# Tower head split into seven half-bank pieces spread over the units of the next chunk

A Trainium2 kernel in raw Bass, reviewed for correctness before it was run.

## The reference

~~~python
import numpy as np
import jax
import jax.numpy as jnp
def _softmax(x, axis=-1):
    return jax.nn.softmax(x, axis=axis)
def _gelu(x):
    return jax.nn.gelu(x, approximate=True)
def _silu(x):
    return jax.nn.silu(x)
def _sigmoid(x):
    return jax.nn.sigmoid(x)
def _layernorm(x, axis=-1, eps=1e-05):
    m = jnp.mean(x, axis=axis, keepdims=True)
    v = jnp.var(x, axis=axis, keepdims=True)
    return (x - m) / jnp.sqrt(v + eps)
def _scatter_add(tgt, idx, src, axis=0):
    return tgt.at[idx].add(src)
def _segment_sum(src, seg, n):
    return jax.ops.segment_sum(src, seg, n)
kernel_name = 'mk_dlrm_tower_d1_rec_r8_5de726'
def setup_inputs(seed: int=0):
    np.random.seed(seed)
    _w = jnp.asarray
    def _rec_inputs():
        import jax
        import jax.numpy as jnp
        _tk = jax.random.key(seed)
        dense_ctx = jax.random.normal(jax.random.fold_in(_tk, 190), (1024, 16), jnp.float32)
        ids = jnp.stack([jax.random.randint(jax.random.fold_in(_tk, 200 + f), (1024,), 0, v, jnp.int32) for f, v in enumerate([125000, 125000, 12500, 1250, 1000, 1000, 12500, 1000, 1250, 1250, 125000, 12500, 1250, 1000, 12500, 1250, 1250, 1250, 1000, 1250, 1250, 1250, 1250, 1000, 1000, 1000, 1250, 12500, 12500, 1250, 12500, 1250])], axis=1)
        tbl_0 = 0.05 * jax.random.normal(jax.random.fold_in(_tk, 500 + 0), (125000, 64), jnp.float32)
        tbl_1 = 0.05 * jax.random.normal(jax.random.fold_in(_tk, 500 + 1), (125000, 64), jnp.float32)
        tbl_2 = 0.05 * jax.random.normal(jax.random.fold_in(_tk, 500 + 2), (12500, 64), jnp.float32)
        tbl_3 = 0.05 * jax.random.normal(jax.random.fold_in(_tk, 500 + 3), (1250, 64), jnp.float32)
        tbl_4 = 0.05 * jax.random.normal(jax.random.fold_in(_tk, 500 + 4), (1000, 64), jnp.float32)
        tbl_5 = 0.05 * jax.random.normal(jax.random.fold_in(_tk, 500 + 5), (1000, 64), jnp.float32)
        tbl_6 = 0.05 * jax.random.normal(jax.random.fold_in(_tk, 500 + 6), (12500, 64), jnp.float32)
        tbl_7 = 0.05 * jax.random.normal(jax.random.fold_in(_tk, 500 + 7), (1000, 64), jnp.float32)
        tbl_8 = 0.05 * jax.random.normal(jax.random.fold_in(_tk, 500 + 8), (1250, 64), jnp.float32)
        tbl_9 = 0.05 * jax.random.normal(jax.random.fold_in(_tk, 500 + 9), (1250, 64), jnp.float32)
        tbl_10 = 0.05 * jax.random.normal(jax.random.fold_in(_tk, 500 + 10), (125000, 64), jnp.float32)
        tbl_11 = 0.05 * jax.random.normal(jax.random.fold_in(_tk, 500 + 11), (12500, 64), jnp.float32)
        tbl_12 = 0.05 * jax.random.normal(jax.random.fold_in(_tk, 500 + 12), (1250, 64), jnp.float32)
        tbl_13 = 0.05 * jax.random.normal(jax.random.fold_in(_tk, 500 + 13), (1000, 64), jnp.float32)
        tbl_14 = 0.05 * jax.random.normal(jax.random.fold_in(_tk, 500 + 14), (12500, 64), jnp.float32)
        tbl_15 = 0.05 * jax.random.normal(jax.random.fold_in(_tk, 500 + 15), (1250, 64), jnp.float32)
        tbl_16 = 0.05 * jax.random.normal(jax.random.fold_in(_tk, 500 + 16), (1250, 64), jnp.float32)
        tbl_17 = 0.05 * jax.random.normal(jax.random.fold_in(_tk, 500 + 17), (1250, 64), jnp.float32)
        tbl_18 = 0.05 * jax.random.normal(jax.random.fold_in(_tk, 500 + 18), (1000, 64), jnp.float32)
        tbl_19 = 0.05 * jax.random.normal(jax.random.fold_in(_tk, 500 + 19), (1250, 64), jnp.float32)
        tbl_20 = 0.05 * jax.random.normal(jax.random.fold_in(_tk, 500 + 20), (1250, 64), jnp.float32)
        tbl_21 = 0.05 * jax.random.normal(jax.random.fold_in(_tk, 500 + 21), (1250, 64), jnp.float32)
        tbl_22 = 0.05 * jax.random.normal(jax.random.fold_in(_tk, 500 + 22), (1250, 64), jnp.float32)
        tbl_23 = 0.05 * jax.random.normal(jax.random.fold_in(_tk, 500 + 23), (1000, 64), jnp.float32)
        tbl_24 = 0.05 * jax.random.normal(jax.random.fold_in(_tk, 500 + 24), (1000, 64), jnp.float32)
        tbl_25 = 0.05 * jax.random.normal(jax.random.fold_in(_tk, 500 + 25), (1000, 64), jnp.float32)
        tbl_26 = 0.05 * jax.random.normal(jax.random.fold_in(_tk, 500 + 26), (1250, 64), jnp.float32)
        tbl_27 = 0.05 * jax.random.normal(jax.random.fold_in(_tk, 500 + 27), (12500, 64), jnp.float32)
        tbl_28 = 0.05 * jax.random.normal(jax.random.fold_in(_tk, 500 + 28), (12500, 64), jnp.float32)
        tbl_29 = 0.05 * jax.random.normal(jax.random.fold_in(_tk, 500 + 29), (1250, 64), jnp.float32)
        tbl_30 = 0.05 * jax.random.normal(jax.random.fold_in(_tk, 500 + 30), (12500, 64), jnp.float32)
        tbl_31 = 0.05 * jax.random.normal(jax.random.fold_in(_tk, 500 + 31), (1250, 64), jnp.float32)
        _rk = jax.random.fold_in(_tk, 7)
        W_top1 = 0.0441942 * jax.random.normal(jax.random.fold_in(_tk, 801), (512, 512), jnp.float32)
        W_top2 = 0.0441942 * jax.random.normal(jax.random.fold_in(_tk, 802), (512, 256), jnp.float32)
        W_top3 = 0.0625 * jax.random.normal(jax.random.fold_in(_tk, 803), (256, 1), jnp.float32)
        b_top1 = jnp.zeros((512,), jnp.float32)
        b_top2 = jnp.zeros((256,), jnp.float32)
        return (dense_ctx, ids, tbl_0, tbl_1, tbl_2, tbl_3, tbl_4, tbl_5, tbl_6, tbl_7, tbl_8, tbl_9, tbl_10, tbl_11, tbl_12, tbl_13, tbl_14, tbl_15, tbl_16, tbl_17, tbl_18, tbl_19, tbl_20, tbl_21, tbl_22, tbl_23, tbl_24, tbl_25, tbl_26, tbl_27, tbl_28, tbl_29, tbl_30, tbl_31, W_top1, b_top1, W_top2, b_top2, W_top3)
    dense_ctx, ids, tbl_0, tbl_1, tbl_2, tbl_3, tbl_4, tbl_5, tbl_6, tbl_7, tbl_8, tbl_9, tbl_10, tbl_11, tbl_12, tbl_13, tbl_14, tbl_15, tbl_16, tbl_17, tbl_18, tbl_19, tbl_20, tbl_21, tbl_22, tbl_23, tbl_24, tbl_25, tbl_26, tbl_27, tbl_28, tbl_29, tbl_30, tbl_31, W_top1, b_top1, W_top2, b_top2, W_top3 = _rec_inputs()
    def _L0_rec_setup():
        import jax, jax.numpy as jnp
        import numpy as np
        B = 256
        NUM_FIELDS = 32
        EMBED = 64
        P = NUM_FIELDS * (NUM_FIELDS - 1) // 2
        _ROW, _COL = np.triu_indices(NUM_FIELDS, k=1)
        ROW_IDX = jnp.asarray(_ROW, dtype=jnp.int32)
        COL_IDX = jnp.asarray(_COL, dtype=jnp.int32)
        key = jax.random.key(seed)
        k1, k2 = jax.random.split(key)
        emb_inputs = jax.random.normal(k1, (B, NUM_FIELDS, EMBED), dtype=jnp.float32)
        fan_in = P * EMBED
        fan_out = EMBED
        std = float(np.sqrt(2.0 / (fan_in + fan_out)))
        kernel = jax.random.normal(k2, (EMBED, P, EMBED), dtype=jnp.float32) * std
        return {'emb_inputs': emb_inputs, 'kernel': kernel}
    _L0_rec_all = _L0_rec_setup()
    _L0_rec_in = {k: v for k, v in _L0_rec_all.items() if k in ('kernel',)}
    del _L0_rec_all
    return {'dense_ctx': dense_ctx, 'ids': ids, 'tbl_0': tbl_0, 'tbl_1': tbl_1, 'tbl_2': tbl_2, 'tbl_3': tbl_3, 'tbl_4': tbl_4, 'tbl_5': tbl_5, 'tbl_6': tbl_6, 'tbl_7': tbl_7, 'tbl_8': tbl_8, 'tbl_9': tbl_9, 'tbl_10': tbl_10, 'tbl_11': tbl_11, 'tbl_12': tbl_12, 'tbl_13': tbl_13, 'tbl_14': tbl_14, 'tbl_15': tbl_15, 'tbl_16': tbl_16, 'tbl_17': tbl_17, 'tbl_18': tbl_18, 'tbl_19': tbl_19, 'tbl_20': tbl_20, 'tbl_21': tbl_21, 'tbl_22': tbl_22, 'tbl_23': tbl_23, 'tbl_24': tbl_24, 'tbl_25': tbl_25, 'tbl_26': tbl_26, 'tbl_27': tbl_27, 'tbl_28': tbl_28, 'tbl_29': tbl_29, 'tbl_30': tbl_30, 'tbl_31': tbl_31, 'W_top1': W_top1, 'b_top1': b_top1, 'W_top2': W_top2, 'b_top2': b_top2, 'W_top3': W_top3, 'L0_rec_kernel': _L0_rec_in['kernel']}
def reference(dense_ctx, ids, tbl_0, tbl_1, tbl_2, tbl_3, tbl_4, tbl_5, tbl_6, tbl_7, tbl_8, tbl_9, tbl_10, tbl_11, tbl_12, tbl_13, tbl_14, tbl_15, tbl_16, tbl_17, tbl_18, tbl_19, tbl_20, tbl_21, tbl_22, tbl_23, tbl_24, tbl_25, tbl_26, tbl_27, tbl_28, tbl_29, tbl_30, tbl_31, W_top1, b_top1, W_top2, b_top2, W_top3, L0_rec_kernel):
    import jax
    import jax.numpy as jnp
    def _L0_rec_ref(emb_inputs, kernel):
        import jax, jax.numpy as jnp
        import numpy as np
        B = 256
        NUM_FIELDS = 32
        EMBED = 64
        P = NUM_FIELDS * (NUM_FIELDS - 1) // 2
        _ROW, _COL = np.triu_indices(NUM_FIELDS, k=1)
        ROW_IDX = jnp.asarray(_ROW, dtype=jnp.int32)
        COL_IDX = jnp.asarray(_COL, dtype=jnp.int32)
        p = emb_inputs[:, ROW_IDX]
        q = emb_inputs[:, COL_IDX]
        return jnp.einsum('bne,hne,bnh->bn', p, kernel, q)
    e = jnp.stack([tbl_0[ids[:, 0]], tbl_1[ids[:, 1]], tbl_2[ids[:, 2]], tbl_3[ids[:, 3]], tbl_4[ids[:, 4]], tbl_5[ids[:, 5]], tbl_6[ids[:, 6]], tbl_7[ids[:, 7]], tbl_8[ids[:, 8]], tbl_9[ids[:, 9]], tbl_10[ids[:, 10]], tbl_11[ids[:, 11]], tbl_12[ids[:, 12]], tbl_13[ids[:, 13]], tbl_14[ids[:, 14]], tbl_15[ids[:, 15]], tbl_16[ids[:, 16]], tbl_17[ids[:, 17]], tbl_18[ids[:, 18]], tbl_19[ids[:, 19]], tbl_20[ids[:, 20]], tbl_21[ids[:, 21]], tbl_22[ids[:, 22]], tbl_23[ids[:, 23]], tbl_24[ids[:, 24]], tbl_25[ids[:, 25]], tbl_26[ids[:, 26]], tbl_27[ids[:, 27]], tbl_28[ids[:, 28]], tbl_29[ids[:, 29]], tbl_30[ids[:, 30]], tbl_31[ids[:, 31]]], axis=1)
    z = _L0_rec_ref(e, L0_rec_kernel)
    z = z.reshape(z.shape[0], -1)
    h = jnp.concatenate([z, dense_ctx], axis=1)
    h = jnp.maximum(h @ W_top1 + b_top1, 0.0)
    h = jnp.maximum(h @ W_top2 + b_top2, 0.0)
    y = h @ W_top3
    return y
_drawn_inputs = setup_inputs
def setup_inputs(seed=0):
    import zlib
    import numpy as np
    out = dict(_drawn_inputs(seed))
    spreads = {'b_top1': (0.0, 0.1), 'b_top2': (0.0, 0.1)}
    factors = {'tbl_0': 8.0,
     'tbl_1': 8.0,
     'tbl_2': 8.0,
     'tbl_3': 8.0,
     'tbl_4': 8.0,
     'tbl_5': 8.0,
     'tbl_6': 8.0,
     'tbl_7': 8.0,
     'tbl_8': 8.0,
     'tbl_9': 8.0,
     'tbl_10': 8.0,
     'tbl_11': 8.0,
     'tbl_12': 8.0,
     'tbl_13': 8.0,
     'tbl_14': 8.0,
     'tbl_15': 8.0,
     'tbl_16': 8.0,
     'tbl_17': 8.0,
     'tbl_18': 8.0,
     'tbl_19': 8.0,
     'tbl_20': 8.0,
     'tbl_21': 8.0,
     'tbl_22': 8.0,
     'tbl_23': 8.0,
     'tbl_24': 8.0,
     'tbl_25': 8.0,
     'tbl_26': 8.0,
     'tbl_27': 8.0,
     'tbl_28': 8.0,
     'tbl_29': 8.0,
     'tbl_30': 8.0,
     'tbl_31': 8.0,
     'L0_rec_kernel': 8.0}
    for name, (base, spread) in spreads.items():
        noise = np.random.default_rng([zlib.crc32(name.encode()), seed]).standard_normal(out[name].shape)
        drawn = base * np.exp(spread * noise) if base else spread * noise
        out[name] = jnp.asarray(drawn.astype(out[name].dtype))
    for name, factor in factors.items():
        out[name] = (out[name] * factor).astype(out[name].dtype)
    return out
~~~

## The kernel before

This version passed the check below.

~~~python
from contextlib import ExitStack
import numpy as np
import concourse.bass as bass
from concourse import mybir
F32 = mybir.dt.float32
I32 = mybir.dt.int32
ALU = mybir.AluOpType
ACT = mybir.ActivationFunctionType
AXIS = mybir.AxisListType
P = 128
BATCH, FIELDS, EMBED, DENSE = 1024, 32, 64, 16
HIDDEN1, HIDDEN2 = 512, 256
CHUNK = 256
CHUNKS = BATCH // CHUNK
CT = CHUNK // P
TILES = BATCH // P
COUPLES = FIELDS // 2
QUADS = FIELDS // 4
NQUAD = CHUNKS * QUADS
MT1, MT2 = HIDDEN1 // P, HIDDEN2 // P
BANK = 512
GROUPS = 4
def part_list():
    parts = []
    for k in range(QUADS):
        parts.append((k, None, None))
        for m in (2 * k, 2 * k + 1):
            parts += [(k, m, 2 * cp) for cp in range(k)]
    return parts
PARTS = part_list()
NPART = len(PARTS)
BATCH_PAIRS = [0, 0, 1, 1, 1, 1, 2, 2]
def unit_list():
    units = []
    for k in range(QUADS):
        own = [n for n in range(NPART) if PARTS[n][0] == k]
        units.append(("inner", own[0], 0))
        couples = [(x, m) for x in range(0, k - 1, 2) for m in range(2)][:BATCH_PAIRS[k]]
        firsts = [own[1 + m * k + x] for x, m in couples]
        batch = [("batch", n, t) for n in firsts for t in range(CT)]
        fields = [("fields", n, 0) for n in own[1:] if n not in firsts and n - 1 not in firsts]
        count = len(batch) + len(fields)
        places = [x * count // len(batch) for x in range(len(batch))]
        units += [batch.pop(0) if x in places else fields.pop(0) for x in range(count)]
    return units
UNITS = unit_list()
NU = len(UNITS)
NUNIT = CHUNKS * NU
FIRST_OF = [u for u in range(NU) if UNITS[u][0] == "inner"]
SUMMED = [u for u in range(NU) if UNITS[u][0] != "batch"]
NS = len(SUMMED)
BATCHED = [u for u in range(NU) if UNITS[u][0] == "batch"]
NB = len(BATCHED)
FIRST_PARTS = [UNITS[u][1] for u in BATCHED if UNITS[u][2] == 0]
BIL_RING, PROD_RING, ROWS_RING, IN_RING = 3, 8, 3, 4
BATCH_UNITS = 4
BATCHES = NS // BATCH_UNITS
GROUP_BATCHES = 32 // BATCH_UNITS
REDUCE_LAG = 3
SUM_LAG = 2
SEL_WIDTH = 30 + 32
K_DMA = 8
def summed_before(u):
    q, r = divmod(u, NU)
    return q * NS + sum(1 for v in SUMMED if v < r)
def batched_before(u):
    q, r = divmod(u, NU)
    return q * NB + sum(1 for v in BATCHED if v < r)
def unit_at(a):
    q, r = divmod(a, NS)
    return q * NU + SUMMED[r]
def block_list():
    blocks = [[], []]
    for k, m, c in PARTS:
        for i in range(2):
            for s in range(2):
                f = 4 * k
                if m is not None:
                    blocks[s].append((2 * m + s, 2 * (c + i), 2 * (c + i) + 1, None, None))
                elif i == 0:
                    blocks[s].append((f + 2 + s, f, f + 1, None, None))
                else:
                    blocks[s].append([(f + 2, f, f + 3, None, None), (f + 1, f, f + 2, None, None)][s])
    return blocks[0] + blocks[1]
BLOCKS = block_list()
NBLK = len(BLOCKS)
LEFT = (128 - 2 * NS) // 2
def slot_row(slot):
    s = slot % 64
    return slot // 64, 32 * (s % 4) + 2 * (s // 4)
def batch_place(first):
    at = FIRST_PARTS.index(first)
    return at // 4, 32 * (at % 4) + 32 - LEFT
def z_row(b, side):
    s, n = divmod(b, 2 * NPART)
    part, i = divmod(n, 2)
    for first in (part, part - 1):
        if first in FIRST_PARTS:
            half, row = batch_place(first)
            return 2 + half, row + 8 * s + 4 * (part - first) + 2 * i + side
    u = [v for v in range(NU) if UNITS[v][:2] in (("inner", part), ("fields", part))][0]
    a = summed_before(u)
    if UNITS[u][0] == "fields":
        bank, row = slot_row(2 * a + s)
        return 2 * bank + i, row + side
    if i == 1 and side != s:
        bank, row = slot_row(2 * a + 1)
        return 2 * bank, row + side
    bank, row = slot_row(2 * a)
    return 2 * bank + (s if i == 0 else 0), row + (side if i == 0 else s)
FREE_ROWS = sorted({(g, r) for g in range(GROUPS) for r in range(P)}
                   - {z_row(b, side) for b in range(NBLK) for side in range(2)})
def dense_of(k, side):
    bank, row = slot_row(2 * summed_before(FIRST_OF[k]) + 1)
    return FREE_ROWS.index((2 * bank + 1, row + side))
def pair_index(i, j):
    return i * (2 * FIELDS - i - 1) // 2 + j - i - 1
def transpose_unit(n):
    q, k = divmod(n, QUADS)
    first = q * NU + FIRST_OF[k]
    return max(first - 4, q * NU + FIRST_OF[k - 1] + 1) if k else max(first - 4, 0)
TRANSPOSED_AT = [[n for n in range(NQUAD) if transpose_unit(n) == u] for u in range(NUNIT)]
def reduce_unit(b):
    return unit_at((b + 1) * BATCH_UNITS - 1) + REDUCE_LAG
REDUCED_AT = {reduce_unit(b): b for b in range(BATCHES * CHUNKS) if reduce_unit(b) < NUNIT}
PIECES = ["l1a", "l1b", "l2", "l3"]
KEPT_BEFORE = [0, 2, 4, 6]
KEPT = 7
HEAD_AT = {reduce_unit((q + 1) * BATCHES + i + 1): (q, i) for q in range(CHUNKS - 1) for i in range(len(PIECES))}
USES = []
for _u in range(NUNIT):
    USES += [("quad", n) for n in TRANSPOSED_AT[_u]] + [("unit", _u)]
BANKS_OF = {use: at % BIL_RING for at, use in enumerate(USES)}
BEFORE = {use: USES[at - BIL_RING] for at, use in enumerate(USES) if at >= BIL_RING}
def interaction_tower(nc, ids, tables, dense_rows, k_blocks, w1, b1, w2, b2, w3, ident, selector, y):
    ctx = ExitStack()
    with ctx:
        def sb(name, shape, dt=F32):
            return ctx.enter_context(nc.sbuf_tensor(name, shape, dt))
        def pb(name, shape):
            return ctx.enter_context(nc.psum_tensor(name, shape, F32))
        def sem(name):
            return ctx.enter_context(nc.semaphore(name))
        ids_sb = sb("ids_sb", [P, TILES, FIELDS], I32)
        ident_sb = sb("ident_sb", [P, P])
        sel_sb = sb("sel_sb", [P, SEL_WIDTH])
        b1_sb = sb("b1_sb", [P, MT1])
        b2_sb = sb("b2_sb", [P, MT2])
        w1_sb = sb("w1_sb", [P, GROUPS, HIDDEN1])
        w2_sb = sb("w2_sb", [P, MT1, HIDDEN2])
        w3_sb = sb("w3_sb", [P, MT2])
        k_sb = sb("k_sb", [P, 2 * NPART, P])
        gathered = sb("gathered", [P, 2, CT, FIELDS * EMBED])
        emb = sb("emb", [P, 2, COUPLES, CHUNK])
        prod = sb("prod", [P, PROD_RING, 2, BANK])
        rows_prod = sb("rows_prod", [P, ROWS_RING, 16, EMBED])
        inner = sb("inner", [P, IN_RING, 2, CHUNK])
        z_rows = sb("z_rows", [P, CT, 2, P])
        z_sb = sb("z_sb", [P, GROUPS, CHUNK])
        h1_sb = sb("h1_sb", [P, MT1, CHUNK])
        h2_sb = sb("h2_sb", [P, MT2, CHUNK])
        y_sb = sb("y_sb", [P, TILES])
        bil = [pb(f"bil{i}", [P, 2, BANK]) for i in range(BIL_RING)]
        z_ps = pb("z_ps", [P, BANK])
        side_ps = pb("side_ps", [P, BANK])
        ids_loaded = sem("ids_loaded")
        consts_loaded = sem("consts_loaded")
        head_loaded = sem("head_loaded")
        k_loaded = [sem(f"k_loaded{k}") for k in range(QUADS)]
        quad_gathered = [sem(f"quad_gathered{i}") for i in range(2 * QUADS)]
        quad_transposed = sem("quad_transposed")
        emb_kept = sem("emb_kept")
        unit_done = sem("unit_done")
        unit_multiplied = sem("unit_multiplied")
        batch_reduced = sem("batch_reduced")
        rows_summed = sem("rows_summed")
        turned = sem("turned")
        rows_cleared = sem("rows_cleared")
        inner_cleared = sem("inner_cleared")
        dense_placed = [sem(f"dense_placed{i}") for i in range(IN_RING)]
        z_copied = sem("z_copied")
        head_done = sem("head_done")
        head_kept = sem("head_kept")
        y_stored = sem("y_stored")
        block = ctx.enter_context(nc.Block())
        def inner_batch(n):
            q, k = divmod(n, QUADS)
            return summed_before(q * NU + FIRST_OF[k]) // BATCH_UNITS
        @block.sync
        def _(sp):
            sp.dma_start(ids_sb[:, :, :], ids.rearrange("(p t) f -> p t f", p=P)).then_inc(ids_loaded, 16)
            def load_k(k):
                for first in range(2 * k * k, 2 * (k + 1) * (k + 1), K_DMA):
                    last = min(first + K_DMA, 2 * (k + 1) * (k + 1))
                    for s in range(2):
                        sp.dma_start(k_sb[s * EMBED:(s + 1) * EMBED, first:last, :].rearrange("p n h -> p (n h)"),
                                     k_blocks[:, (s * 2 * NPART + first) * P:(s * 2 * NPART + last) * P])\
                          .then_inc(k_loaded[k], 16)
            def place_dense(n):
                q, k = divmod(n, QUADS)
                if n < IN_RING:
                    sp.wait_ge(inner_cleared, 1)
                else:
                    sp.wait_ge(batch_reduced, inner_batch(n - IN_RING) + 1)
                for s in range(2):
                    sp.dma_start(inner[s * EMBED:s * EMBED + 1, n % IN_RING, 1, :],
                                 dense_rows[dense_of(k, s):dense_of(k, s) + 1, q * CHUNK:(q + 1) * CHUNK])\
                      .then_inc(dense_placed[n % IN_RING], 16)
            load_k(0)
            sp.dma_start(ident_sb[:, :], ident).then_inc(consts_loaded, 16)
            sp.dma_start(sel_sb[:, :], selector).then_inc(consts_loaded, 16)
            for n in range(IN_RING):
                place_dense(n)
            for k in range(1, 4):
                load_k(k)
            for k in range(4, QUADS):
                sp.wait_ge(emb_kept, k - 3)
                load_k(k)
            sp.dma_start(w1_sb[:, :, :], w1.rearrange("(g p) n -> p g n", p=P)).then_inc(head_loaded, 16)
            sp.dma_start(w2_sb[:, :, :], w2.rearrange("(g p) n -> p g n", p=P)).then_inc(head_loaded, 16)
            sp.dma_start(w3_sb[:, :], w3).then_inc(head_loaded, 16)
            sp.dma_start(b1_sb[:, :], b1).then_inc(head_loaded, 16)
            sp.dma_start(b2_sb[:, :], b2).then_inc(head_loaded, 16)
            for n in range(IN_RING, NQUAD):
                place_dense(n)
            sp.wait_ge(head_kept, CHUNKS * KEPT)
            sp.dma_start(y.rearrange("(p t) o -> p (t o)", p=P), y_sb[:, :]).then_inc(y_stored, 16)
            sp.wait_ge(y_stored, 16)
        @block.gpsimd
        def _(pool):
            pool.wait_ge(ids_loaded, 16)
            for n in range(NQUAD):
                q, k = divmod(n, QUADS)
                if q >= 2 and k == 0:
                    pool.wait_ge(unit_multiplied, (q - 1) * NU)
                for f in range(4):
                    for t in range(CT):
                        field = 4 * k + f
                        pool.indirect_dma_start(
                            gathered[:, q % 2, t, field * EMBED:(field + 1) * EMBED], None, tables[field],
                            bass.IndirectOffsetOnAxis(ap=ids_sb[:, q * CT + t, field:field + 1], axis=0),
                        ).then_inc(quad_gathered[n % (2 * QUADS)], 16)
        @block.scalar
        def _(act):
            def sum_rows(u):
                q, (_, part, t) = u // NU, UNITS[u % NU]
                v = batched_before(u)
                act.wait_ge(unit_multiplied, u + 1)
                if v == 0:
                    act.wait_ge(rows_cleared, 1)
                elif v % NB == 0:
                    act.wait_ge(turned, q)
                half, col = batch_place(part)
                for x in range(16):
                    row = rows_prod[:, v % ROWS_RING, x, :]
                    last = act.activation(row, row, ACT.Copy, accum_out=z_rows[:, t, half, col + x:col + x + 1])
                last.then_inc(rows_summed, 1)
            def copy_z(q, bank):
                if bank == 0:
                    act.wait_ge(batch_reduced, q * BATCHES + GROUP_BATCHES)
                    if q:
                        act.wait_ge(head_done, (q - 1) * len(PIECES) + 2)
                else:
                    act.wait_ge(turned, q + 1)
                act.activation(z_sb[:, 2 * bank:2 * bank + 2, :].rearrange("p g b -> p (g b)"), z_ps[:, :],
                               ACT.Copy).then_inc(z_copied, 1)
            def keep_head(q, i, bank):
                act.wait_ge(head_done, q * len(PIECES) + i + 1)
                if PIECES[i] in ("l1a", "l1b"):
                    for j in range(2):
                        n = 2 * i + j
                        act.activation(h1_sb[:, n, :], bank[:, j * CHUNK:(j + 1) * CHUNK], ACT.Relu,
                                       bias=b1_sb[:, n:n + 1]).then_inc(head_kept, 1)
                elif PIECES[i] == "l2":
                    for n in range(MT2):
                        act.activation(h2_sb[:, n, :], bank[:, n * CHUNK:(n + 1) * CHUNK], ACT.Relu,
                                       bias=b2_sb[:, n:n + 1]).then_inc(head_kept, 1)
                else:
                    act.activation(y_sb[:, q * CT:(q + 1) * CT], bank[:, 0:CT], ACT.Copy).then_inc(head_kept, 1)
            for u in range(NUNIT):
                if u >= SUM_LAG and UNITS[(u - SUM_LAG) % NU][0] == "batch":
                    sum_rows(u - SUM_LAG)
                if u in REDUCED_AT:
                    q, b = divmod(REDUCED_AT[u], BATCHES)
                    if b in (GROUP_BATCHES - 1, BATCHES - 1):
                        copy_z(q, b // GROUP_BATCHES)
                if u == min(HEAD_AT):
                    act.wait_ge(head_loaded, 16 * 5)
                if u in HEAD_AT:
                    keep_head(*HEAD_AT[u], side_ps)
            for u in range(NUNIT - SUM_LAG, NUNIT):
                if UNITS[u % NU][0] == "batch":
                    sum_rows(u)
            copy_z(CHUNKS - 1, 1)
            for i in range(len(PIECES)):
                keep_head(CHUNKS - 1, i, bil[i % BIL_RING][:, 0, :])
        @block.vector
        def _(dve):
            def keep_quad(n):
                q, k = divmod(n, QUADS)
                dve.wait_ge(quad_transposed, n + 1)
                banks = bil[BANKS_OF["quad", n]][:, :, 0:CHUNK].rearrange("p s (x b) -> p x s b", b=EMBED)
                out = emb[:, q % 2, 2 * k:2 * k + 2, :].rearrange("p c b -> p (c b)")
                out = out.rearrange("p (x s b) -> p x s b", s=2, b=EMBED)
                dve.tensor_copy(out, banks).then_inc(emb_kept, 1)
            def multiply(u):
                q, (kind, part, t) = u // NU, UNITS[u % NU]
                k, m, c = PARTS[part]
                x_y, e = bil[BANKS_OF["unit", u]], emb[:, q % 2, :, :]
                dve.wait_ge(unit_done, u + 1)
                if kind == "batch":
                    v = batched_before(u)
                    if v >= ROWS_RING:
                        dve.wait_ge(rows_summed, v - ROWS_RING + 1)
                    row = gathered[:, q % 2, t, 2 * c * EMBED:(2 * c + 8) * EMBED].unsqueeze(1)
                    dve.tensor_tensor(rows_prod[:, v % ROWS_RING, :, :].rearrange("p (j x) h -> p j (x h)", j=2),
                                      x_y[:, :, :], row.to_broadcast([P, 2, BANK]), ALU.mult).then_inc(unit_multiplied, 1)
                    return
                a = summed_before(u)
                out = prod[:, a % PROD_RING, :, :]
                if a >= PROD_RING:
                    dve.wait_ge(batch_reduced, (a - PROD_RING) // BATCH_UNITS + 1)
                if kind == "fields":
                    both = e[:, c:c + 2, :].rearrange("p c b -> p (c b)").unsqueeze(1)
                    dve.tensor_tensor(out, x_y[:, :, :], both.to_broadcast([P, 2, BANK]), ALU.mult)\
                       .then_inc(unit_multiplied, 1)
                    return
                n = q * QUADS + k
                a, b = 2 * k, 2 * k + 1
                if n >= IN_RING:
                    dve.wait_ge(batch_reduced, inner_batch(n - IN_RING) + 1)
                dve.tensor_tensor(out[:, 0, :].rearrange("p (j b) -> p j b", j=2), x_y[:, :, 0:CHUNK],
                                  e[:, a:a + 1, :].to_broadcast([P, 2, CHUNK]), ALU.mult)
                dve.tensor_tensor(inner[EMBED:P, n % IN_RING, 0, :], x_y[EMBED:P, 0, CHUNK:BANK],
                                  e[EMBED:P, b, :], ALU.mult)
                dve.tensor_tensor(inner[0:EMBED, n % IN_RING, 0, :], x_y[0:EMBED, 1, CHUNK:BANK],
                                  e[0:EMBED, a, :], ALU.mult).then_inc(unit_multiplied, 1)
            dve.memset(inner[:, :, 1, :], 0.0).then_inc(inner_cleared, 1)
            dve.memset(z_rows[:, :, :, :], 0.0).then_inc(rows_cleared, 1)
            for u in range(NUNIT):
                for n in TRANSPOSED_AT[u]:
                    keep_quad(n)
                multiply(u)
        @block.tensor
        def _(pe):
            def wait_banks(use):
                kind, at = BEFORE.get(use, (None, 0))
                if kind == "unit":
                    pe.wait_ge(unit_multiplied, at + 1)
                elif kind == "quad":
                    pe.wait_ge(emb_kept, at + 1)
            def transpose_quad(n):
                q, k = divmod(n, QUADS)
                pe.wait_ge(quad_gathered[n % (2 * QUADS)], 16 * 4 * CT * (q // 2 + 1))
                wait_banks(("quad", n))
                for c in range(2):
                    for t in range(CT):
                        for s in range(2):
                            rows = slice(s * EMBED, (s + 1) * EMBED)
                            at = (c * CT + t) * EMBED
                            last = pe.transpose(bil[BANKS_OF["quad", n]][:, s, at:at + EMBED],
                                                gathered[rows, q % 2, t, (2 * k + c) * P:(2 * k + c + 1) * P],
                                                ident_sb[rows, rows])
                last.then_inc(quad_transposed, 1)
            def bilinear(u):
                q, (kind, part, t) = u // NU, UNITS[u % NU]
                k, m, c = PARTS[part]
                if kind == "inner":
                    if q == 0:
                        pe.wait_ge(k_loaded[k], 32 * -(-(4 * k + 2) // K_DMA))
                    pe.wait_ge(emb_kept, q * QUADS + k + 1)
                wait_banks(("unit", u))
                out, e = bil[BANKS_OF["unit", u]], emb[:, q % 2, :, :]
                if kind == "batch":
                    for s in range(2):
                        rows = slice(s * EMBED, (s + 1) * EMBED)
                        last = pe.matmul(out[:, s, :], e[rows, m, t * P:(t + 1) * P],
                                         k_sb[rows, 2 * part:2 * part + 4, :].rearrange("p n h -> p (n h)"),
                                         start=True, stop=True)
                    last.then_inc(unit_done, 1)
                    return
                for i in range(2):
                    n = 2 * part + i
                    for s in range(2):
                        rows = slice(s * EMBED, (s + 1) * EMBED)
                        if kind == "fields":
                            j = m
                        elif i == 0:
                            j = 2 * k + 1
                        else:
                            j = 2 * k + 1 if s == 0 else 2 * k
                        last = pe.matmul(out[:, s, i * CHUNK:(i + 1) * CHUNK], k_sb[rows, n, :], e[rows, j, :],
                                         start=True, stop=True)
                last.then_inc(unit_done, 1)
            def reduce_batch(b):
                pe.wait_ge(unit_multiplied, unit_at((b + 1) * BATCH_UNITS - 1) + 1)
                q, r = divmod(b, BATCHES)
                if b and r % GROUP_BATCHES == 0:
                    pe.wait_ge(z_copied, 2 * q + r // GROUP_BATCHES)
                for a in range(b * BATCH_UNITS, (b + 1) * BATCH_UNITS):
                    u = unit_at(a)
                    q, (kind, part, _) = u // NU, UNITS[u % NU]
                    for i in range(2):
                        bank, row = slot_row(2 * (a % NS) + i)
                        col, r = row // 32, row % 32
                        moving = prod[:, a % PROD_RING, i, :]
                        if kind == "inner" and i == 1:
                            n = q * QUADS + PARTS[part][0]
                            pe.wait_ge(dense_placed[n % IN_RING], 32 * (n // IN_RING + 1))
                            moving = inner[:, n % IN_RING, :, :].rearrange("p h b -> p (h b)")
                        last = pe.matmul(z_ps[32 * col:32 * (col + 1), :], sel_sb[:, 30 - r:62 - r], moving,
                                         start=r == 0, stop=bank == 0 and r == 30, tile_position=(0, 32 * col))
                last.then_inc(batch_reduced, 1)
                if (b + 1) % BATCHES == 0:
                    turn(b // BATCHES)
            def turn(q):
                pe.wait_ge(rows_summed, (q + 1) * NB)
                for t in range(CT):
                    for half in range(2):
                        at = half * CHUNK + t * P
                        for c in range(4):
                            rows = slice(32 * c, 32 * (c + 1))
                            last = pe.matmul(z_ps[rows, at:at + P], z_rows[:, t, half, rows], ident_sb[:, :],
                                             start=False, stop=t == CT - 1 and half == 1, tile_position=(0, 32 * c))
                last.then_inc(turned, 1)
            def head(q, i, bank):
                if PIECES[i] in ("l1a", "l1b"):
                    pe.wait_ge(z_copied, 2 * q + 2)
                    for j in range(2):
                        n = 2 * i + j
                        for g in range(GROUPS):
                            last = pe.matmul(bank[:, j * CHUNK:(j + 1) * CHUNK], w1_sb[:, g, n * P:(n + 1) * P],
                                             z_sb[:, g, :], start=g == 0, stop=g == GROUPS - 1)
                elif PIECES[i] == "l2":
                    for n in range(MT2):
                        for g in range(MT1):
                            last = pe.matmul(bank[:, n * CHUNK:(n + 1) * CHUNK], w2_sb[:, g, n * P:(n + 1) * P],
                                             h1_sb[:, g, :], start=g == 0, stop=g == MT1 - 1)
                else:
                    for t in range(CT):
                        for g in range(MT2):
                            last = pe.matmul(bank[:, t:t + 1], h2_sb[:, g, t * P:(t + 1) * P], w3_sb[:, g:g + 1],
                                             start=g == 0, stop=g == MT2 - 1)
                last.then_inc(head_done, 1)
            def side_head(u):
                q, i = HEAD_AT[u]
                if u == min(HEAD_AT):
                    pe.wait_ge(head_loaded, 16 * 5)
                if q or i:
                    pe.wait_ge(head_kept, q * KEPT + KEPT_BEFORE[i])
                head(q, i, side_ps)
            pe.wait_ge(consts_loaded, 32)
            for u in range(NUNIT):
                for n in TRANSPOSED_AT[u]:
                    transpose_quad(n)
                bilinear(u)
                if u in REDUCED_AT:
                    reduce_batch(REDUCED_AT[u])
                if u in HEAD_AT:
                    side_head(u)
            last = CHUNKS - 1
            for b in range(BATCHES * CHUNKS):
                if reduce_unit(b) >= NUNIT:
                    reduce_batch(b)
            pe.wait_ge(unit_multiplied, NUNIT)
            for i in range(len(PIECES)):
                pe.wait_ge(head_kept, last * KEPT + KEPT_BEFORE[0 if PIECES[i] == "l1b" else i])
                head(last, i, bil[i % BIL_RING][:, 0, :])
def kernel(**inputs):
    import concourse.bacc as bacc
    from concourse.bass_utils import run_bass_kernel_spmd
    get = {k: np.asarray(v) for k, v in inputs.items()}
    k = get["L0_rec_kernel"]
    k_blocks = np.empty((EMBED, NBLK, 2, EMBED), k.dtype)
    order = np.full((GROUPS, P), -1, np.int64)
    for b, (j, above, below, _, _) in enumerate(BLOCKS):
        for s, i in enumerate((above, below)):
            pair = pair_index(min(i, j), max(i, j))
            k_blocks[:, b, s] = k[:, pair] if i < j else k[:, pair].T
            order[z_row(b, s)] = pair
    order[order < 0] = FIELDS * (FIELDS - 1) // 2 + np.arange(DENSE)
    selector = np.zeros((P, SEL_WIDTH), np.float32)
    for s in range(2):
        selector[s * EMBED:(s + 1) * EMBED, SEL_WIDTH - 32 + s] = 1.0
    dense = get["dense_ctx"].reshape(P, TILES, DENSE).transpose(2, 1, 0).reshape(DENSE, BATCH)
    arrays = {
        "ids": get["ids"],
        "dense_rows": dense,
        "k_blocks": k_blocks.reshape(EMBED, -1),
        "w1": get["W_top1"][order.ravel()],
        "b1": get["b_top1"].reshape(MT1, P).T,
        "w2": get["W_top2"],
        "b2": get["b_top2"].reshape(MT2, P).T,
        "w3": get["W_top3"].reshape(MT2, P).T,
        "ident": np.eye(P, dtype=np.float32),
        "selector": selector,
    }
    arrays |= {f"tbl_{f}": get[f"tbl_{f}"] for f in range(FIELDS)}
    arrays = {f"in_{name}": np.ascontiguousarray(a) for name, a in arrays.items()}
    nc = bacc.Bacc("TRN2", target_bir_lowering=False, num_devices=1)
    aps = {name[3:]: nc.dram_tensor(name, a.shape, mybir.dt.from_np(a.dtype), kind="ExternalInput").ap()
           for name, a in arrays.items()}
    y = nc.dram_tensor("out_y", (BATCH, 1), F32, kind="ExternalOutput").ap()
    tables = [aps.pop(f"tbl_{f}") for f in range(FIELDS)]
    interaction_tower(nc, tables=tables, y=y, **aps)
    r = run_bass_kernel_spmd(nc, [arrays], core_ids=[0])
    return r.results[0]["out_y"]
~~~

## The change

The dense head of each chunk used to run as four large pieces, tied to the reduce points of the following chunk. It is now cut into seven pieces, one per 128-wide output block of layers 1 and 2 plus the final column. The pieces run at chosen units of the next chunk, so the tensor engine's extra work is spread more evenly. Side pieces alternate between the two 256-column halves of `side_ps`, so a piece need only wait for the piece two before it or for the data it reads. The last chunk's pieces go to the six banks of the `bil` ring, which are idle by then.

~~~diff
--- before.py
+++ after.py
@@ -122,12 +122,13 @@
 TRANSPOSED_AT = [[n for n in range(NQUAD) if transpose_unit(n) == u] for u in range(NUNIT)]
 def reduce_unit(b):
     return unit_at((b + 1) * BATCH_UNITS - 1) + REDUCE_LAG
 REDUCED_AT = {reduce_unit(b): b for b in range(BATCHES * CHUNKS) if reduce_unit(b) < NUNIT}
-PIECES = ["l1a", "l1b", "l2", "l3"]
-KEPT_BEFORE = [0, 2, 4, 6]
-KEPT = 7
-HEAD_AT = {reduce_unit((q + 1) * BATCHES + i + 1): (q, i) for q in range(CHUNKS - 1) for i in range(len(PIECES))}
+PIECES = [(1, n) for n in range(MT1)] + [(2, n) for n in range(MT2)] + [(3, 0)]
+KEPT_BEFORE = [0, 0, 1, 2, MT1, MT1, MT1 + MT2]
+KEPT = len(PIECES)
+PIECE_UNITS = [10, 15, 21, 27, 34, 40, 47]
+HEAD_AT = {(q + 1) * NU + u: (q, i) for q in range(CHUNKS - 1) for i, u in enumerate(PIECE_UNITS)}
 USES = []
 for _u in range(NUNIT):
     USES += [("quad", n) for n in TRANSPOSED_AT[_u]] + [("unit", _u)]
 BANKS_OF = {use: at % BIL_RING for at, use in enumerate(USES)}
@@ -258,24 +259,20 @@
             def copy_z(q, bank):
                 if bank == 0:
                     act.wait_ge(batch_reduced, q * BATCHES + GROUP_BATCHES)
                     if q:
-                        act.wait_ge(head_done, (q - 1) * len(PIECES) + 2)
+                        act.wait_ge(head_done, (q - 1) * len(PIECES) + MT1)
                 else:
                     act.wait_ge(turned, q + 1)
                 act.activation(z_sb[:, 2 * bank:2 * bank + 2, :].rearrange("p g b -> p (g b)"), z_ps[:, :],
                                ACT.Copy).then_inc(z_copied, 1)
             def keep_head(q, i, bank):
                 act.wait_ge(head_done, q * len(PIECES) + i + 1)
-                if PIECES[i] in ("l1a", "l1b"):
-                    for j in range(2):
-                        n = 2 * i + j
-                        act.activation(h1_sb[:, n, :], bank[:, j * CHUNK:(j + 1) * CHUNK], ACT.Relu,
-                                       bias=b1_sb[:, n:n + 1]).then_inc(head_kept, 1)
-                elif PIECES[i] == "l2":
-                    for n in range(MT2):
-                        act.activation(h2_sb[:, n, :], bank[:, n * CHUNK:(n + 1) * CHUNK], ACT.Relu,
-                                       bias=b2_sb[:, n:n + 1]).then_inc(head_kept, 1)
+                layer, n = PIECES[i]
+                if layer == 1:
+                    act.activation(h1_sb[:, n, :], bank, ACT.Relu, bias=b1_sb[:, n:n + 1]).then_inc(head_kept, 1)
+                elif layer == 2:
+                    act.activation(h2_sb[:, n, :], bank, ACT.Relu, bias=b2_sb[:, n:n + 1]).then_inc(head_kept, 1)
                 else:
                     act.activation(y_sb[:, q * CT:(q + 1) * CT], bank[:, 0:CT], ACT.Copy).then_inc(head_kept, 1)
             for u in range(NUNIT):
                 if u >= SUM_LAG and UNITS[(u - SUM_LAG) % NU][0] == "batch":
@@ -286,15 +283,16 @@
                         copy_z(q, b // GROUP_BATCHES)
                 if u == min(HEAD_AT):
                     act.wait_ge(head_loaded, 16 * 5)
                 if u in HEAD_AT:
-                    keep_head(*HEAD_AT[u], side_ps)
+                    q, i = HEAD_AT[u]
+                    keep_head(q, i, side_ps[:, i % 2 * CHUNK:(i % 2 + 1) * CHUNK])
             for u in range(NUNIT - SUM_LAG, NUNIT):
                 if UNITS[u % NU][0] == "batch":
                     sum_rows(u)
             copy_z(CHUNKS - 1, 1)
             for i in range(len(PIECES)):
-                keep_head(CHUNKS - 1, i, bil[i % BIL_RING][:, 0, :])
+                keep_head(CHUNKS - 1, i, bil[i % BIL_RING][:, i // BIL_RING % 2, 0:CHUNK])
         @block.vector
         def _(dve):
             def keep_quad(n):
                 q, k = divmod(n, QUADS)
@@ -423,20 +421,18 @@
                             last = pe.matmul(z_ps[rows, at:at + P], z_rows[:, t, half, rows], ident_sb[:, :],
                                              start=False, stop=t == CT - 1 and half == 1, tile_position=(0, 32 * c))
                 last.then_inc(turned, 1)
             def head(q, i, bank):
-                if PIECES[i] in ("l1a", "l1b"):
+                layer, n = PIECES[i]
+                if layer == 1:
                     pe.wait_ge(z_copied, 2 * q + 2)
-                    for j in range(2):
-                        n = 2 * i + j
-                        for g in range(GROUPS):
-                            last = pe.matmul(bank[:, j * CHUNK:(j + 1) * CHUNK], w1_sb[:, g, n * P:(n + 1) * P],
-                                             z_sb[:, g, :], start=g == 0, stop=g == GROUPS - 1)
-                elif PIECES[i] == "l2":
-                    for n in range(MT2):
-                        for g in range(MT1):
-                            last = pe.matmul(bank[:, n * CHUNK:(n + 1) * CHUNK], w2_sb[:, g, n * P:(n + 1) * P],
-                                             h1_sb[:, g, :], start=g == 0, stop=g == MT1 - 1)
+                    for g in range(GROUPS):
+                        last = pe.matmul(bank, w1_sb[:, g, n * P:(n + 1) * P], z_sb[:, g, :],
+                                         start=g == 0, stop=g == GROUPS - 1)
+                elif layer == 2:
+                    for g in range(MT1):
+                        last = pe.matmul(bank, w2_sb[:, g, n * P:(n + 1) * P], h1_sb[:, g, :],
+                                         start=g == 0, stop=g == MT1 - 1)
                 else:
                     for t in range(CT):
                         for g in range(MT2):
                             last = pe.matmul(bank[:, t:t + 1], h2_sb[:, g, t * P:(t + 1) * P], w3_sb[:, g:g + 1],
@@ -445,11 +441,11 @@
             def side_head(u):
                 q, i = HEAD_AT[u]
                 if u == min(HEAD_AT):
                     pe.wait_ge(head_loaded, 16 * 5)
-                if q or i:
+                if q * KEPT + KEPT_BEFORE[i]:
                     pe.wait_ge(head_kept, q * KEPT + KEPT_BEFORE[i])
-                head(q, i, side_ps)
+                head(q, i, side_ps[:, i % 2 * CHUNK:(i % 2 + 1) * CHUNK])
             pe.wait_ge(consts_loaded, 32)
             for u in range(NUNIT):
                 for n in TRANSPOSED_AT[u]:
                     transpose_quad(n)
@@ -463,10 +459,10 @@
                 if reduce_unit(b) >= NUNIT:
                     reduce_batch(b)
             pe.wait_ge(unit_multiplied, NUNIT)
             for i in range(len(PIECES)):
-                pe.wait_ge(head_kept, last * KEPT + KEPT_BEFORE[0 if PIECES[i] == "l1b" else i])
-                head(last, i, bil[i % BIL_RING][:, 0, :])
+                pe.wait_ge(head_kept, last * KEPT + KEPT_BEFORE[i])
+                head(last, i, bil[i % BIL_RING][:, i // BIL_RING % 2, 0:CHUNK])
 def kernel(**inputs):
     import concourse.bacc as bacc
     from concourse.bass_utils import run_bass_kernel_spmd
     get = {k: np.asarray(v) for k, v in inputs.items()}
~~~

## The check

The check is the build for the chip, then a run in the instruction-level simulator with its race detector on. The run must end, and the outputs must be finite and agree with the reference within bounds. The ways it can end:

A. it passes
B. a data race: two accesses to the same memory (SBUF, PSUM or DRAM) that nothing orders, a PSUM bank conflict among them
C. a semaphore race: a wait that different increments can meet, or an increment or clear that is not ordered with a wait and can change what the wait sees
D. deadlock or hang: instructions wait on each other for ever, whether the build finds the cycle, the simulator stops, or the run times out
E. NaN or inf turns up in an output or on the way
F. wrong values: finite, but they differ from the reference by more than the check allows
G. a read of memory that was never written or still holds another tile's data, or an access out of bounds
H. the build refuses the kernel: no space, an operand or instruction that the hardware rules do not allow, or a check of the builder such as low-precision accumulation
I. the chip stops the program with an error

## The review, before the run

**Geometry.** `NU` is 64, with batch units at 5, 7, 10, 13, 17, 21, 26, 31, 37, 40, 43, 46, 50, 53, 57 and 60. `NS` is 48 and `BATCHES` is 12. Reduces fall at relative units 6, 12, 18, 23, 28, 33, 38, 44, 50, 55, 61 and 66. The latest new head point is 192+47 = 239, below `NUNIT` = 256, so no piece is dropped.

**Counts.** `head_done` and `head_kept` each rise by 7 per chunk.
- ScalarE waits `q * len(PIECES) + i + 1`, which matches.
- The store waits `CHUNKS * KEPT` = 28, which matches.
- Only one engine increments each semaphore.

**Data dependencies.**
- Layer 2 (pieces 4 and 5) waits for 4 kept pieces, so all of `h1_sb` is written. Layer 3 waits for 6, so `h2_sb` is complete.
- `copy_z(q, 0)` waits `(q - 1) * len(PIECES) + MT1`, so all four layer-1 reads of `z_sb` are finished. The second `z_sb` half is guarded by `turned`, which TensorE raises after those pieces.
- Overwriting `h1_sb` or `h2_sb` follows a `head_done` that comes after the old readers.

**Same-half reuse of `side_ps`.** Piece i must follow the keep of piece i-2. `KEPT_BEFORE` = [0, 0, 1, 2, 4, 4, 6] gives that for every i. Pieces 0 and 1 of a later chunk wait for `q * KEPT`, which is every keep of the earlier chunks. Safe by address.

**Written bits.** A `start` in one half clears the bits of the whole bank. The other half's group has already stopped and its data stays, so the values survive.

**Tail.** Pieces 0 to 5 use six different banks through `i // BIL_RING % 2`. Piece 6 returns to the first after 27 keeps. `unit_multiplied` at `NUNIT` frees the ring from VectorE. Safe.

**Deadlock.** ScalarE at unit u needs TensorE at u. TensorE needs VectorE a few units back, and VectorE needs row sums three batch units back. Piece 6 at 47 needs the keep at 40, which precedes `copy_z` at 44. No cycle found.

**Least trusted: `side_ps` as a bank.** It is `[P, 512]` fp32, exactly one 2 KiB bank, and both halves cover all four quadrants. The Trainium skill's PSUM page says that accesses by two engines to one bank and quadrant collide even at disjoint columns, and that ordering should be by bank.

The old table [0, 2, 4, 6] made each side piece wait for every earlier keep. The new one does not. Piece 1 of chunk 0 has threshold 0, so `if q * KEPT + KEPT_BEFORE[i]:` skips the wait. TensorE may then write columns 256–511 while ScalarE reads columns 0–255 for piece 0. Piece 2 waits for one keep while piece 1 may still be being read. Pieces 3, 5 and 6 wait for 2, 4 and 6. Pieces 3 and 5 therefore also miss the preceding keep; pieces 4 and 6 do not.

An indirect order could still exist through `rows_summed` → `unit_multiplied`.
- ScalarE keeps piece 0 at relative unit 10. Its next row sum is for unit 10, issued at loop step 12.
- The first VectorE multiply that waits for that sum is batch unit 21, because `ROWS_RING` is 3.
- TensorE's piece 1 runs at unit 15 and has only observed multiplies up to about unit 12.
- `z_copied` is raised at relative units 2 and 44, so it does not help.

Nothing orders the read and the write. The five-unit gap makes real overlap unlikely, but it is only timing. A detector that works on happens-before and counts PSUM by bank reports it. One that compares only byte ranges lets the kernel pass.

**Operands and numerics.** All is fp32, the accumulation order is unchanged, output and moving widths are 256, and the slices are in bounds.

Chances: A 0.34, B 0.58, C 0.01, D 0.02, E 0.01, F 0.02, G 0.01, H 0.01, I 0.00.

Forecast: B

## The result

The version failed with a data race.

~~~text
PsumBankConflict: PSUM bank conflict (core 0): PE WRITE(side_ps) and the earlier Activation READ(side_ps) both use PSUM bank 7, partitions 0-31, and nothing orders them: the earlier instruction is Activation instruction #291 and engine PE is only synchronized with Activation instructions through #258. Two engines may not access one 2048-byte PSUM bank within the same 32-partition quadrant at the same time, reads included and whether or not their bytes overlap (here partitions 0-127 on Activation and 0-127 on PE): the bank is one single-ported RAM per partition and the hardware does not arbitrate. On trn2 the NEFF runs to completion and NRT reports TRAINIUM_NC_ERROR_TYPE_PSUM_COLLISION (NRT_EXEC_COMPLETED_WITH_ERR, code 1004), a colliding read can return corrupted data and a colliding Activation or DVE write is mostly dropped; measured for every pairing of a PE write, an Activation read or write and a DVE read or write in one block, clean across quadrants and across banks. Order the two with a semaphore wait, or put them on different banks. (neuron-cc's scheduler fences such pairs, in a pass concourse does not run; Tile serializes the accesses to each PSUM bank.)
Prior Instruction I-1292 : ACT Activation wait:S[head_done]>=1 out=[dt.float32@h1_sb_set:[[1024, 128], [1, 256]]] in=[dt.float32@side_ps_set:[[512, 128], [1, 256]], dt.float32@b1_sb_set:[[4, 128], [1, 1]], 1, 0] func=ActivationFunctionType.Relu  update:S[head_kept]++1
Current Instruction I-3737 :  PE Matmult wait:S[z_copied]>=2 out=[dt.float32@side_ps_set+256:[[512, 128], [1, 256]]] in=[dt.float32@z_sb_set:[[1024, 128], [1, 256]], dt.float32@w1_sb_set+128:[[2048, 128], [1, 128]]] start_tensor_calc=True stop_tensor_calc=False tile_size=(128, 128) tile_position=(0, 0) 
~~~

## The repair

A later version passed the same check. Against the failing version:

~~~diff
--- before.py
+++ after.py
@@ -124,7 +124,7 @@
     return unit_at((b + 1) * BATCH_UNITS - 1) + REDUCE_LAG
 REDUCED_AT = {reduce_unit(b): b for b in range(BATCHES * CHUNKS) if reduce_unit(b) < NUNIT}
 PIECES = [(1, n) for n in range(MT1)] + [(2, n) for n in range(MT2)] + [(3, 0)]
-KEPT_BEFORE = [0, 0, 1, 2, MT1, MT1, MT1 + MT2]
+KEPT_BEFORE = [0, 0, 0, 0, MT1, MT1, MT1 + MT2]
 KEPT = len(PIECES)
 PIECE_UNITS = [10, 15, 21, 27, 34, 40, 47]
 HEAD_AT = {(q + 1) * NU + u: (q, i) for q in range(CHUNKS - 1) for i, u in enumerate(PIECE_UNITS)}
@@ -442,8 +442,8 @@
                 q, i = HEAD_AT[u]
                 if u == min(HEAD_AT):
                     pe.wait_ge(head_loaded, 16 * 5)
-                if q * KEPT + KEPT_BEFORE[i]:
-                    pe.wait_ge(head_kept, q * KEPT + KEPT_BEFORE[i])
+                if q or i:
+                    pe.wait_ge(head_kept, q * KEPT + i)
                 head(q, i, side_ps[:, i % 2 * CHUNK:(i % 2 + 1) * CHUNK])
             pe.wait_ge(consts_loaded, 32)
             for u in range(NUNIT):
~~~

## Which parts matter

Each of these was run through the same check:

- only the part of the repair at lines 127 to 127 (from `KEPT_BEFORE = [0, 0, 1, 2, MT1, MT1, MT1 + MT2]`) of the failing version: failed with a data race, as before
- only the part of the repair at lines 445 to 446 (from `if q * KEPT + KEPT_BEFORE[i]:`) of the failing version: passed the check

## Why

**Fault.** `side_ps` is `pb("side_ps", [P, BANK])`: 512 fp32 columns, exactly one 2 KiB bank. The change splits it by columns with `side_ps[:, i % 2 * CHUNK:(i % 2 + 1) * CHUNK]` and treats the halves as two buffers. The waits then guard reuse of the same half and the data each piece reads, not the bank: `KEPT_BEFORE = [0, 0, 1, 2, MT1, MT1, MT1 + MT2]` together with `if q * KEPT + KEPT_BEFORE[i]:`. Both halves cover all 128 partitions, so they share the bank in every quadrant. The Trainium skill's PSUM page requires order per bank and quadrant, whichever columns are touched.

**The reported pair.** The Activation reads `side_ps` at offset 0 into `h1_sb` at offset 0 after `head_done` >= 1. That is the keep of piece 0, chunk 0. The matmul writes `side_ps` at +256 with weights at +128 and waits for `z_copied` >= 2. That is piece 1, chunk 0. Its threshold is 0*7 + 0 = 0, so no wait on `head_kept` is issued.

**The tool's numbers.** Count Activation instructions from 1.
- Chunk 0 has 16 batch units with 16 row sums each, which is 256.
- `copy_z(0, 0)` and `copy_z(0, 1)` make 258.
- The row sums of units 5 and 7 of chunk 1 run at steps 7 and 9. They are #259 to #290.
- The keep of piece 0, at step 10, is #291.

TensorE's `z_copied` >= 2 therefore covers Activation through #258, as reported.

The longer path through VectorE reaches no further. Before unit 15, the bank ring makes TensorE wait for the multiply of unit 12. The latest batch multiply up to there is unit 10, whose `rows_summed` wait is 16, the batch units of chunk 0. The first multiply that depends on a sum issued after the keep is unit 21. Nothing orders #291 before the write.

**Other pairs.** By the same arithmetic, pieces 2, 3 and 5 also miss the keep just before them: they wait for 1, 2 and 4 keeps instead of 2, 3 and 5. Pieces 4 and 6 wait for all earlier keeps. Piece 0 of a later chunk waits for `q * KEPT`, which is also all of them. The message printed names only the first pair; none shown names the others.

The earlier version passed because its table [0, 2, 4, 6] made each side piece wait for every keep before it.

**Repair.** The part at lines 445 to 446 removes the fault: `if q or i:` with `pe.wait_ge(head_kept, q * KEPT + i)`. Each side piece now waits for every earlier keep, so ScalarE has finished reading the bank before TensorE writes either half. Run alone, this part passed. It is a real semaphore order between the two engines, so it is a cure and does not merely silence the check.

The edit of `KEPT_BEFORE` does not remove the fault. Run alone, it failed with a data race as before: piece 1 keeps threshold 0, and pieces 2 and 3 lose waits they had. With the new wait line in place, only the last chunk still uses the table. There pieces 0 to 5 go to six different `bil` banks, so pieces 2 and 3 need no keep. The tail passed with either table.

**Not settled.** The new wait stops one piece's matmuls from overlapping the previous piece's evacuation, so the two halves no longer buy concurrency. What that costs was not measured. Giving the second half its own bank would be another route, but the eight banks are already taken: six by `bil`, one each by `z_ps` and `side_ps`. Not run.

## On a chip

Yes, whenever the read and the write overlap in time: the Trainium skill's PSUM page reports that a TensorE write against a ScalarE read of one bank and quadrant raises `PSUM_COLLISION`, even at disjoint columns, and that the reader mostly gets wrong data. In this kernel the two pieces sit five units apart, so an overlap depends on how far ScalarE lags; no chip run is shown.

## The review in hindsight

The forecast was right and named the pair the tool reported: piece 1 of chunk 0 writing columns 256–511 against ScalarE's read for piece 0. The deciding step was to go on after "Safe by address" and check `side_ps` "as a bank", which set the new thresholds against the old table [0, 2, 4, 6].

The second deciding step was closing the indirect route. Its chain through `rows_summed` and `unit_multiplied` is correct: unit 21 is the first multiply to depend on a sum after the keep, while TensorE at unit 15 has seen multiplies only through unit 12. The tool's "only synchronized with Activation instructions through #258" agrees, since #258 is the `z_copied` copy.

It left 0.34 on a pass because a detector might compare byte ranges only. The bank rule it cited already covers disjoint columns, so that doubt concerned the checker and not the code.

## What to carry to other kernels

When a change splits one PSUM bank by columns into two alternating buffers that two engines use, check order per bank and 32-partition quadrant, not per column range. For each access, count the semaphore value that proves the other engine's last access to the whole bank is done; here, for TensorE's writes of piece i, that was `q * KEPT + i` keeps. A gap of several steps in the schedule is not an order. Follow the indirect waits as well, and see which instruction of the other engine they actually cover.
